# A change to a kernel

A Trainium2 kernel in raw Bass. Each change is traced through the code before it is run; then its result is given, and at the end why.

## The inputs

From the reference program:

~~~python
kernel_name = 'mk_cond_resid_d2_seqx_r2_2d6c65'
~~~

The reference program's inputs, by name, type and shape:

~~~text
x: float32 [16, 512, 512]
cond_1024: float32 [16, 512]
L0_cond_base_up: float32 [512, 512]
L0_cond_base_down: float32 [512, 512]
L0_cond_ln_gamma: float32 [512]
L0_cond_ln_beta: float32 [512]
L0_cond_W1: float32 [512, 512]
L0_cond_bias1: float32 [512]
L0_cond_W2: float32 [512, 16384]
L0_cond_bias2: float32 [16384]
L1_cond_Wx: float32 [512, 512]
L1_cond_Wh: float32 [512, 512]
L1_cond_b: float32 [512]
~~~

## The kernel

This version passes the check below. Parts that the changes do not touch are left out, as marked.

~~~python
from contextlib import ExitStack
import concourse.bass as bass
from concourse import mybir
P = 128
F32 = mybir.dt.float32
F32R = mybir.dt.float32r
BF16 = mybir.dt.bfloat16
U32 = mybir.dt.uint32
ALU = mybir.AluOpType
ACT = mybir.ActivationFunctionType
AX = mybir.AxisListType
RANK = 8
LN_EPS = 1e-5
PARTS = 3
GROUPS = 2
REPS = 2
HI, LO = 0, 1
PASSES = ((HI, HI), (HI, LO), (LO, HI))
BULK_BANKS = 6
BANK_XT = (0, 1, 3, 0)
BANK_Y = (2, 4, 1, 2)
BANK_U = 5
BANK_MID = (3, 4, 0, 1)
BANK_V = 2
BANK_OUT = (5, 3, 4, 0)
BANK_XW = (1, 2, 5, 3)
def portions(costs, slots):
    total, out, i, at = sum(costs), [], 0, 0.0
    for n in range(slots):
        first = i
        while i < len(costs) and at + costs[i] / 2 <= total * (n + 1) / slots:
            at += costs[i]
            i += 1
        out.append((first, i if n < slots - 1 else len(costs)))
    return out
def dense_items(kt, rank):
    main = [[(m, k, p) for k in range(kt) for p in range(len(PASSES))] for m in range(kt)]
    low = [[(m, g, -1 - w) for g in range(GROUPS) for w in (HI, LO)] for m in range(kt)]
    if rank:
        items = main[0] + main[1][:6] + low[0] + main[1][6:] + low[1]
    else:
        items = main[0][:9] + main[1][:9] + main[0][9:] + main[1][9:]
    for m in range(2, kt):
        items += main[m] + (low[m] if rank else [])
    return items
SLOT_XT = (0, 4)
SLOT_Y = (1, 5)
SLOT_U = (2, 6)
SLOT_MID = (6, 14)
SLOT_V = (14, 16)
SLOT_OUT = (16, 24)
SLOT_XW = (24, 32)
def build(nc: bass.Bass, x, cond, down, up, gamma, beta, w1, bias1, w2, bias2, wx, wh, b, y):
    B, T, D = x.shape
    KT = D // P
    TC = 512 // B
    NC = T // TC
    HT = KT // 2
    COLS = B * TC
    JB = P // TC
    JT = B // JB
    GB = B // GROUPS
    GC = GB * TC
    QUARTER = D * RANK
    W2C = P * RANK
    assert COLS == 512 and GB * RANK * REPS == P and NC % 2 == 0 and KT == JT == 4 and TC == 32
    with ExitStack() as ctx:
        def sb(name, shape, dt=F32):
            return ctx.enter_context(nc.sbuf_tensor(name, shape, dt))
        def psum(name, shape, dt=F32):
            return ctx.enter_context(nc.psum_tensor(name, shape, dt))
        def sem(name):
            return ctx.enter_context(nc.semaphore(name))
        down_s = sb("down_s", [P, 2, KT, D], F32R)
        up_s = sb("up_s", [P, 2, KT, D], F32R)
        wx_s = sb("wx_s", [P, 2, KT, D], F32R)
        wh_s = sb("wh_s", [P, PARTS, KT, D], BF16)
        a2_s = sb("a2_s", [P, 2, KT, GROUPS, P], F32R)
        b1_s = sb("b1_s", [P, 2, KT, GROUPS, P], F32R)
        b2_s = sb("b2_s", [P, 2, GROUPS, D], F32R)
        a1_s = sb("a1_s", [P, 2, GROUPS, D], F32R)
        RING = 5
        work = sb("work", [P, RING + 1, KT * 512])
        x1 = work[:, 0:2, :].rearrange("p s (k n) -> p s k n", k=KT)
        xw = work[:, 2:4, :].rearrange("p s (k n) -> p s k n", k=KT)
        xn = work[:, 4, :].rearrange("p (j n) -> p j n", j=JT)
        yn = work[:, 5, :].rearrange("p (j n) -> p j n", j=JT)
        stage = sb("stage", [P, 2, KT, D])
        act_s = sb("act_s", [P, 2, KT, COLS], F32R)
        mid_s = sb("mid_s", [P, 2, KT, COLS], F32R)
        gel = sb("gel", [P, 2, COLS])
        rank = sb("rank", [P, COLS])
# ... lines 93 to 110 left out
        vT = sb("vT", [P, 4, KT])
# ... lines 112 to 114 left out
        R = [rec[:, f, 0:HT * 4 * B].rearrange("p (m j b) -> p m j b", m=HT, j=4) for f in range(2)]
        bulk = psum("bulk", [P, BULK_BANKS, 512])
# ... lines 117 to 142 left out
        h0_done = sem("h0_done")
        y_tr = sem("y_tr")
        x_tr = sem("x_tr")
        u_mm = sem("u_mm")
        mid_mm = sem("mid_mm")
        v_mm = sem("v_mm")
        out_mm = sem("out_mm")
        xw_mm = sem("xw_mm")
        rec_mm = sem("rec_mm")
        y_done = sem("y_done")
        xhi_done = sem("xhi_done")
        xlo_done = sem("xlo_done")
        rank_sel = sem("rank_sel")
        rank_rnd = sem("rank_rnd")
        rank_done = sem("rank_done")
        gel_done = sem("gel_done")
        mid_done = sem("mid_done")
        x1_part = sem("x1_part")
        x1_done = sem("x1_done")
        x1hi_done = sem("x1hi_done")
        x1lo_done = sem("x1lo_done")
        xw_done = sem("xw_done")
        z_done = sem("z_done")
        tanh_done = sem("tanh_done")
        rem_done = sem("rem_done")
        h_done = sem("h_done")
        xw_placed = sem("xw_placed")
        sum_done = sem("sum_done")
        w2_v = w2.rearrange("(k p) n -> p k n", p=P)
        W2_TILES = [(q, dt) for q in (2, 3, 1, 0) for dt in range(KT)]
        def need(eng, s, n):
            if not isinstance(n, int) or n > 0:
                eng.wait_ge(s, n)
        def dma_x(eng, c, j):
            for i in range(JB):
                eng.dma_start(xn[i * TC:(i + 1) * TC, j, :],
                              x[j * JB + i, bass.ds(c * TC, TC), :]).then_inc(x_in[j], 16)
        block = ctx.enter_context(nc.Block())
        def plan(rank, slots):
            items = dense_items(KT, rank)
            parts = portions([1 if p >= 0 else 0.5 for _, _, p in items], slots[1] - slots[0])
            ends = {max(i for i, it in enumerate(items) if it[0] == m): m for m in range(KT)}
            starts = {min(i for i, it in enumerate(items) if it[0] == m): m for m in range(KT)}
            at = {m: slots[0] + next(n for n, (a, z) in enumerate(parts) if a <= i < z) for i, m in ends.items()}
            return items, parts, starts, ends, at
        MID, OUT, XW = plan(True, SLOT_MID), plan(True, SLOT_OUT), plan(False, SLOT_XW)
        MID_AT, OUT_AT, XW_AT = MID[-1], OUT[-1], XW[-1]
        def tile_at(at, t):
            return [m for m in range(KT) if at[m] == t]
        def run_chunks(eng, chunk):
            chunk(-1, 0, recur=False, y_on=False)
            chunk(0, 0, y_on=False)
            with eng.Fori(0, (NC - 2) // 2) as i:
                chunk(i * 2 + 1, 1)
                chunk(i * 2 + 2, 0)
            chunk(NC - 1, 1, bulk_on=False)
            chunk(NC, 0, recur=False, bulk_on=False)
        @block.sync
        def _(sp):
            sp.dma_start(cn[:, 0, :], cond).then_inc(cond_in, 16)
            for v, vec in enumerate((gamma, beta, bias1, b)):
                sp.dma_start(vecs[v * KT:(v + 1) * KT, :], vec.rearrange("(k p) -> k p", p=P)).then_inc(vec_in, 16)
            for q in range(4):
                sp.dma_start(bias2T[:, q], bias2[q * QUARTER:(q + 1) * QUARTER].rearrange(
                    "(k p r) -> p k r", p=P, r=RANK)).then_inc(small_in, 16)
            sp.dma_start(work[:, RING - 1, :].rearrange("p (k n) -> p k n", k=KT),
                         w1.rearrange("(k p) n -> p k n", p=P)).then_inc(w1_in, 16)
            def load_w2(n):
                q, dt = W2_TILES[n // 2]
                if n == RING - 1:
                    sp.wait_ge(hT_mm, 1)
                if n >= RING:
                    sp.wait_ge(row_mm, n - RING + 1)
                c0 = q * QUARTER + dt * W2C + n % 2 * 512
                sp.dma_start(work[:, n % RING, :].rearrange("p (k n) -> p k n", k=KT),
                             w2_v[:, :, c0:c0 + 512]).then_inc(w2_in[n % RING], 16)
            for n in range(RING - 1):
                load_w2(n)
            for n, w in enumerate((down, up)):
                sp.dma_start(stage[:, n], w.rearrange("(k p) n -> p k n", p=P)).then_inc(stage_in[n], 16)
            for n in range(RING - 1, 2 * RING):
                load_w2(n)
            for n, w in enumerate((wx, wh)):
                if n == 0:
                    sp.wait_ge(stage_used, 1)
                else:
                    sp.wait_ge(up_tr, KT)
                sp.dma_start(stage[:, n], w.rearrange("(k p) n -> p k n", p=P)).then_inc(stage_in[n], 16)
            for n in range(2 * RING, 2 * len(W2_TILES)):
                load_w2(n)
            sp.wait_ge(row_mm, 2 * len(W2_TILES) - 2)
            for j in range(JT):
                dma_x(sp, 0, j)
            def next_x(c):
                sp.wait_ge(x_tr, c * KT)
                for j in range(JT):
                    dma_x(sp, c, j)
            def store_y(c):
                for j in range(JT):
                    sp.wait_ge(y_done, c * JT + j + 1)
                    for i in range(JB):
                        sp.dma_start(y[j * JB + i, bass.ds(c * TC, TC), :],
                                     yn[i * TC:(i + 1) * TC, j, :]).then_inc(y_out[j], 16)
            next_x(1)
            next_x(2)
            with sp.Fori(0, NC - 3) as c:
                next_x(c + 3)
                store_y(c)
            for c in range(NC - 3, NC):
                store_y(c)
            for j in range(JT):
                sp.wait_ge(y_out[j], 16 * JB * NC)
        @block.gpsimd
        def _(pool):
            nc.gpsimd.memset(ident[:], 0.0).then_inc(pool_set, 1)
            nc.gpsimd.memset(mask_b[:], 1.0).then_inc(pool_set, 1)
            pool.wait_ge(pool_set, 2)
            nc.gpsimd.affine_select(out=ident[:], in_=ident[:], compare_op=ALU.not_equal, fill=1.0, base=0,
                                    pattern=[[-1, P]], channel_multiplier=1).then_inc(pool_set, 1)
            for rep in range(REPS):
                m = mask_b[:, rep, :]
                base = -rep * GB * RANK
                nc.gpsimd.affine_select(out=m, in_=m, compare_op=ALU.is_ge, fill=0.0, base=base,
                                        pattern=[[-RANK, GB]], channel_multiplier=1).then_inc(pool_set, 1)
                pool.wait_ge(pool_set, 4 + 2 * rep)
                nc.gpsimd.affine_select(out=m, in_=m, compare_op=ALU.is_ge, fill=0.0, base=RANK - 1 - base,
                                        pattern=[[RANK, GB]], channel_multiplier=-1).then_inc(pool_set, 1)
            def chunk(c, par, recur=True, bulk_on=True, y_on=True):
                if not recur:
                    return
                for t in range(TC):
                    n = c * TC + t
                    if t == 0:
                        need(pool, x1lo_done, (c + 1) * KT)
                    pool.wait_ge(tanh_done, 2 * n + 2)
                    xs = x1[:, par].rearrange("p k (b t) -> p k b t", t=TC)[:, :, :, t]
                    nc.gpsimd.tensor_tensor(xs, xs, hf[:, t % 4], ALU.add).then_inc(sum_done, 1)
            run_chunks(pool, chunk)
        @block.scalar
        def _(act):
            act.wait_ge(chain, 5)
            nc.scalar.activation(ln[:, 4:5], ln[:, 3:4], ACT.Sqrt).then_inc(sqrt_done, 1)
            act.wait_ge(hT_mm, 1)
            act.wait_ge(vT_done, 1)
            for m in range(KT):
                last = nc.scalar.activation(hT[:, m, :], bulk[:, 1, m * B:(m + 1) * B], ACT.Gelu,
                                            bias=vT[:, 2, m:m + 1])
            last.then_inc(hT_done, 1)
            for n in range(2 * len(W2_TILES)):
                act.wait_ge(row_mm, n + 1)
                if n >= 4:
                    act.wait_ge(fac_mm, n // 2 - 1)
                nc.scalar.copy(wrow[:, n // 2 % 2, n % 2 * 512:n % 2 * 512 + 512],
                               bulk[0:B, 2 + n % 2, :]).then_inc(row_done, 1)
            def place(par, t, f):
                nc.scalar.activation(R[f][:, :, 3, :],
                                     xw[:, par].rearrange("p k (b t) -> p k b t", t=TC)[:, f * HT:(f + 1) * HT, :, t],
                                     ACT.Copy).then_inc(xw_placed, 1)
            def chunk(c, par, recur=True, bulk_on=True, y_on=True):
                nxt, np_ = c + 1, 1 - par if recur else par
                for t in range(TC):
                    for f in range(2) if recur else ():
                        n = c * TC + t
                        half = slice(f * HT, (f + 1) * HT)
                        act.wait_ge(z_done, 2 * n + f + 1)
                        nc.scalar.activation(hs[:, half, 0, :], z[:, half], ACT.Tanh)
                        if f == 0 and not (isinstance(n, int) and n < 4):
                            act.wait_ge(sum_done, n - 3)
                        nc.scalar.activation(hf[:, t % 4, half], z[:, half], ACT.Tanh).then_inc(tanh_done, 1)
                        if t + 1 < TC:
                            place(par, t + 1, f)
                    if bulk_on and SLOT_XT[0] <= t < SLOT_XT[1]:
                        k = t - SLOT_XT[0]
                        act.wait_ge(x_tr, nxt * KT + k + 1)
                        if k == 0:
                            need(act, xw_mm, nxt * KT)
                        nc.scalar.copy(act_s[:, HI, k], bulk[:, BANK_XT[k], :]).then_inc(xhi_done, 1)
                    if y_on and SLOT_Y[0] <= t < SLOT_Y[1]:
                        j = t - SLOT_Y[0]
                        act.wait_ge(y_tr, (c - 1) * JT + j + 1)
                        nc.scalar.copy(yn[:, j, :], bulk[:, BANK_Y[j], :]).then_inc(y_done, 1)
                    if y_on and recur and t == TC - 1:
                        for j in range(JT):
                            act.wait_ge(y_out[j], 16 * JB * c)
                    if not bulk_on:
                        continue
                    for m in tile_at(MID_AT, t):
                        act.wait_ge(mid_mm, nxt * KT + m + 1)
                        need(act, mid_done, nxt * KT + m - 1)
                        if m == 0:
                            need(act, out_mm, nxt * KT)
                        nc.scalar.activation(gel[:, m % 2], bulk[:, BANK_MID[m], :], ACT.Gelu)
                        nc.scalar.activation(mid_s[:, HI, m], bulk[:, BANK_MID[m], :],
                                             ACT.Gelu).then_inc(gel_done, 1)
                    for m in tile_at(OUT_AT, t - 1):
                        act.wait_ge(x1_done, nxt * KT + m + 1)
                        nc.scalar.copy(act_s[:, HI, m], x1[:, np_, m]).then_inc(x1hi_done, 1)
                    for m in tile_at(XW_AT, t):
                        act.wait_ge(xw_mm, nxt * KT + m + 1)
                        nc.scalar.activation(xw[:, np_, m], bulk[:, BANK_XW[m], :], ACT.Identity,
                                             bias=vT[:, 3, m:m + 1]).then_inc(xw_done, 1)
                if bulk_on:
                    for f in range(2):
                        if recur:
                            act.wait_ge(z_done, 2 * TC * (c + 1) - 1 + f)
                        act.wait_ge(xw_done, nxt * KT + (f + 1) * HT)
                        place(np_, 0, f)
            run_chunks(act, chunk)
        @block.vector
        def _(dve):
            links = [0]
            def link(ins):
                links[0] += 1
                ins.then_inc(chain, 1)
                dve.wait_ge(chain, links[0])
            dve.wait_ge(cond_in, 16)
            link(nc.vector.tensor_reduce(ln[:, 0:1], cn[:, 0, :], AX.X, ALU.add))
            link(nc.vector.tensor_scalar(ln[:, 1:2], ln[:, 0:1], 1.0 / D, None, ALU.mult))
            link(nc.vector.tensor_scalar(cn[:, 1, :], cn[:, 0, :], ln[:, 1:2], None, ALU.subtract))
            link(nc.vector.tensor_tensor_reduce(out=gel[0:B, 0, :], in0=cn[:, 1, :], in1=cn[:, 1, :], scale=1.0,
                                                scalar=0.0, op0=ALU.mult, op1=ALU.add, accum_out=ln[:, 2:3]))
            link(nc.vector.tensor_scalar(ln[:, 3:4], ln[:, 2:3], 1.0 / D, LN_EPS, ALU.mult, ALU.add))
            dve.wait_ge(sqrt_done, 1)
            link(nc.vector.reciprocal(ln[:, 5:6], ln[:, 4:5]))
            link(nc.vector.tensor_scalar(ln[:, 6:7], ln[:, 5:6], ln[:, 5:6], ln[:, 3:4], ALU.mult, ALU.mult))
            link(nc.vector.tensor_scalar(ln[:, 7:8], ln[:, 6:7], -0.5, 1.5, ALU.mult, ALU.add))
            link(nc.vector.tensor_scalar(ln[:, 6:7], ln[:, 7:8], ln[:, 5:6], None, ALU.mult))
            link(nc.vector.tensor_scalar(cn[:, 1, :], cn[:, 1, :], ln[:, 6:7], None, ALU.mult))
            dve.wait_ge(vec_tr, 1)
            nc.vector.tensor_copy(vT[:], bulk[:, 2, 0:4 * KT].rearrange("p (v k) -> p v k", v=4)).then_inc(vT_done, 1)
            dve.wait_ge(cond_tr, 1)
            dve.wait_ge(vT_done, 1)
            dve.wait_ge(small_in, 64)
            for k in range(KT):
                last = nc.vector.tensor_scalar(cT[:, k, :], bulk[:, 0, k * B:(k + 1) * B], vT[:, 0, k:k + 1],
                                               vT[:, 1, k:k + 1], ALU.mult, ALU.add)
            last.then_inc(cT_done, 1)
            h0 = bulk[:, 0, KT * B:2 * KT * B].rearrange("p (k b) -> p k b", k=KT)
# ... lines 381 to 394 left out
            def split(dst, n):
                link(nc.vector.tensor_copy(dst[:, HI], stage[:, n]))
                nc.vector.tensor_tensor(dst[:, LO], stage[:, n], dst[:, HI].bitcast(F32),
                                        ALU.subtract).then_inc(stage_used, 1)
            def factor(n):
# ... lines 400 to 414 left out
                else:
                    dst = (a1_s if q == 0 else b2_s)[:, :, :, dt * P:(dt + 1) * P]
                    src = bulk[:, 4 + n % 2, 0:GROUPS * P].rearrange("p (g n) -> p g n", g=GROUPS)
                    dve.wait_ge(fac_tr, (n % 8) - 3 if n < 8 else (n - 12) + 5)
                link(nc.vector.tensor_copy(dst[:, HI], src))
                nc.vector.tensor_tensor(dst[:, LO], src, dst[:, HI].bitcast(F32), ALU.subtract).then_inc(fac_split, 1)
            dve.wait_ge(stage_in[0], 16)
            split(down_s, 0)
# ... lines 423 to 430 left out
            dve.wait_ge(stage_in[0], 32)
            split(wx_s, 0)
            for n in range(4, 6):
                factor(n)
# ... lines 435 to 440 left out
            link(nc.vector.tensor_tensor(wh_s[:, 2], stage[:, 1], wh_s[:, 1], ALU.subtract))
            for n in range(8, len(W2_TILES)):
                factor(n)
            def chunk(c, par, recur=True, bulk_on=True, y_on=True):
                nxt, np_ = c + 1, 1 - par if recur else par
                for t in range(TC):
                    if recur:
                        n = c * TC + t
                        for f in range(2):
                            dve.wait_ge(rec_mm, 2 * n + f + 1)
                            nc.vector.tensor_reduce(z[:, f * HT:(f + 1) * HT], R[f].rearrange("p m j b -> p m b j"),
                                                    AX.X, ALU.add).then_inc(z_done, 1)
                        for f in range(2):
                            half = slice(f * HT, (f + 1) * HT)
                            dve.wait_ge(tanh_done, 2 * n + f + 1)
                            nc.vector.tensor_tensor(hs[:, half, 1, :], hf[:, t % 4, half], hs[:, half, 0, :],
                                                    ALU.subtract)
                            nc.vector.tensor_tensor(hrem[:, half], hf[:, t % 4, half], hs[:, half, 0, :],
                                                    ALU.subtract).then_inc(rem_done, 1)
                            dve.wait_ge(rem_done, 2 * n + f + 1)
                            nc.vector.tensor_tensor(hs[:, half, 2, :], hrem[:, half], hs[:, half, 1, :],
                                                    ALU.subtract).then_inc(h_done, 1)
                    if not bulk_on:
                        continue
                    if SLOT_XT[0] <= t < SLOT_XT[1]:
                        k = t - SLOT_XT[0]
                        dve.wait_ge(xhi_done, nxt * KT + k + 1)
                        nc.vector.tensor_tensor(act_s[:, LO, k], bulk[:, BANK_XT[k], :],
                                                act_s[:, HI, k].bitcast(F32), ALU.subtract).then_inc(xlo_done, 1)
                    for e, last_slot, mm, bank in ((0, SLOT_U[1] - 1, u_mm, BANK_U), (1, SLOT_V[1] - 1, v_mm, BANK_V)):
                        if t == last_slot:
                            dve.wait_ge(mm, nxt + 1)
                            nc.vector.tensor_copy(seen[:], bulk[:, bank, 0:1])
                            nc.vector.copy_predicated(rank[:], mask[:], bulk[:, bank, :]).then_inc(rank_sel, 1)
                        if t == last_slot + 1:
                            dve.wait_ge(rank_sel, 2 * nxt + e + 1)
                            nc.vector.tensor_copy(rank_hi[:], rank[:]).then_inc(rank_rnd, 1)
                            dve.wait_ge(rank_rnd, 2 * nxt + e + 1)
                            if e == 0:
                                need(dve, out_mm, nxt * KT)
                            else:
                                dve.wait_ge(mid_mm, (nxt + 1) * KT)
                            nc.vector.scalar_tensor_tensor(out=rank_s[:], in0=rank_hi[:].bitcast(F32),
                                                           scalar=negsel[:, 0:1], in1=rank[:], op0=ALU.mult,
                                                           op1=ALU.add).then_inc(rank_done, 1)
                    for m in tile_at(MID_AT, t - 1):
                        dve.wait_ge(gel_done, nxt * KT + m + 1)
                        nc.vector.tensor_tensor(mid_s[:, LO, m], gel[:, m % 2], mid_s[:, HI, m].bitcast(F32),
                                                ALU.subtract).then_inc(mid_done, 1)
                    for m in tile_at(OUT_AT, t):
                        dve.wait_ge(out_mm, nxt * KT + m + 1)
                        if m == 0:
                            need(dve, y_tr, c * JT)
                        nc.vector.scalar_tensor_tensor(out=x1[:, np_, m], in0=act_s[:, LO, m].bitcast(F32), scalar=2.0,
                                                       in1=bulk[:, BANK_OUT[m], :], op0=ALU.mult,
                                                       op1=ALU.add).then_inc(x1_part, 1)
                        dve.wait_ge(x1_part, nxt * KT + m + 1)
                        nc.vector.scalar_tensor_tensor(out=x1[:, np_, m], in0=act_s[:, HI, m].bitcast(F32), scalar=2.0,
                                                       in1=x1[:, np_, m], op0=ALU.mult,
                                                       op1=ALU.add).then_inc(x1_done, 1)
                    for m in tile_at(OUT_AT, t - 1):
                        dve.wait_ge(x1hi_done, nxt * KT + m + 1)
                        nc.vector.tensor_tensor(act_s[:, LO, m], x1[:, np_, m], act_s[:, HI, m].bitcast(F32),
                                                ALU.subtract).then_inc(x1lo_done, 1)
            run_chunks(dve, chunk)
        @block.tensor
        def _(pe):
# ... lines 508 to 535 left out
            def turn(n):
                pe.wait_ge(fac_done, n + 1)
                if n >= 2:
                    pe.wait_ge(fac_split, n - 1)
                for g in range(GROUPS):
                    last = nc.tensor.transpose(bulk[:, 4 + n % 2, g * P:(g + 1) * P],
                                               fac[:, n % 2, g].rearrange("p e b r -> p (e b r)"), ident[:])
                last.then_inc(fac_tr, 1)
            def spread(n):
                pe.wait_ge(row_done, 2 * n + 2)
                if n >= 2:
                    pe.wait_ge(fac_done, n - 1)
                wv = wrow[:, n % 2, :].rearrange("b (d r) -> b d r", r=RANK)
                for r in range(RANK):
                    last = nc.tensor.transpose(bulk[:, n % 2, r * B:(r + 1) * B], wv[:, :, r], ident[0:B, 0:B])
                last.then_inc(fac_mm, 1)
# ... lines 552 to 566 left out
            turn(len(W2_TILES) - 1)
            pe.wait_ge(fac_split, len(W2_TILES))
            def rank_in(out_bank, fac_s, src, k):
                for g in range(GROUPS):
                    for p, (a, w) in enumerate(PASSES):
                        last = nc.tensor.matmul(bulk[:, out_bank, g * GC:(g + 1) * GC], fac_s[:, w, k, g, :],
                                                src[:, a, k, g * GC:(g + 1) * GC], start=(k == g == p == 0),
                                                stop=(k == KT - 1 and p == len(PASSES) - 1), skip_group_check=True)
                return last
            def dense(stage_plan, i, banks, w_s, src, rank_f, done):
                items, _, starts, ends, _ = stage_plan
                m, k, p = items[i]
                if p >= 0:
                    a, w = PASSES[p]
                    mm = nc.tensor.matmul(bulk[:, banks[m], :], w_s[:, w, k, m * P:(m + 1) * P], src[:, a, k, :],
                                          start=(i in starts), stop=(i in ends), skip_group_check=True)
                else:
                    mm = nc.tensor.matmul(bulk[:, banks[m], k * GC:(k + 1) * GC],
                                          rank_f[:, -1 - p, k, m * P:(m + 1) * P], rank_s[:, k * GC:(k + 1) * GC],
                                          start=False, stop=(i in ends), skip_group_check=True)
                if i in ends:
                    mm.then_inc(done, 1)
            def quadrant(fo, fi):
                for m in range(HT):
                    for k in range(fi * HT, (fi + 1) * HT):
                        for q in range(PARTS):
                            n = fo * HT + m
                            last = nc.tensor.matmul(R[fo][:, m, 0:PARTS, :], wh_s[:, q, k, n * P:(n + 1) * P],
                                                    hs[:, k, :, :], start=(m == k == q == 0),
                                                    stop=(k == KT - 1 and q == PARTS - 1), skip_group_check=True)
                return last
            def chunk(c, par, recur=True, bulk_on=True, y_on=True):
                nxt, np_ = c + 1, 1 - par if recur else par
                for t in range(TC):
                    if recur:
                        n = c * TC + t
                        need(pe, h_done, 2 * n - 1)
                        pe.wait_ge(xw_placed, 2 * n + 1)
                        quadrant(0, 0)
                        pe.wait_ge(xw_placed, 2 * n + 2)
                        quadrant(1, 0)
                        need(pe, h_done, 2 * n)
                        quadrant(0, 1).then_inc(rec_mm, 1)
                        quadrant(1, 1).then_inc(rec_mm, 1)
                    if bulk_on and SLOT_XT[0] <= t < SLOT_XT[1]:
                        k = t - SLOT_XT[0]
                        if k == 1:
                            need(pe, xw_done, nxt * KT - 3)
                        if k == 2:
                            need(pe, xw_done, nxt * KT)
                        if k == 3:
                            pe.wait_ge(xlo_done, nxt * KT + 1)
                        for j in range(JT):
                            if k == 0:
                                pe.wait_ge(x_in[j], 16 * JB * (nxt + 1))
                            last = nc.tensor.transpose(bulk[:, BANK_XT[k], j * P:(j + 1) * P],
                                                       xn[:, j, k * P:(k + 1) * P], ident[:])
                        last.then_inc(x_tr, 1)
                    if y_on and SLOT_Y[0] <= t < SLOT_Y[1]:
                        j = t - SLOT_Y[0]
                        if j == 0:
                            pe.wait_ge(sum_done, c * TC)
                            if recur:
                                pe.wait_ge(xw_done, c * KT + 2)
                        if j == 2 and bulk_on:
                            pe.wait_ge(xlo_done, nxt * KT + 2)
                        if j == 3:
                            pe.wait_ge(y_done, (c - 1) * JT + 1)
                        for k in range(KT):
                            last = nc.tensor.transpose(bulk[:, BANK_Y[j], k * P:(k + 1) * P],
                                                       x1[:, 1 - par, k, j * P:(j + 1) * P], ident[:])
                        last.then_inc(y_tr, 1)
                    if not bulk_on:
                        continue
                    if SLOT_U[0] <= t < SLOT_U[1]:
                        k = t - SLOT_U[0]
                        pe.wait_ge(xlo_done, nxt * KT + k + 1)
                        last = rank_in(BANK_U, a2_s, act_s, k)
                        if k == KT - 1:
                            last.then_inc(u_mm, 1)
                    if SLOT_MID[0] <= t < SLOT_MID[1]:
                        for i in range(*MID[1][t - SLOT_MID[0]]):
                            m, _, p = MID[0][i]
                            if i in MID[2] and m in (1, 3) and y_on:
                                pe.wait_ge(y_done, (c - 1) * JT + (2 if m == 1 else 3))
                            if p == -1 and m == 0:
                                pe.wait_ge(rank_done, 2 * nxt + 1)
                            dense(MID, i, BANK_MID, down_s, act_s, b2_s, mid_mm)
                    if SLOT_V[0] <= t < SLOT_V[1]:
                        if t == SLOT_V[0] and y_on:
                            pe.wait_ge(y_done, c * JT)
                        for k in (2 * (t - SLOT_V[0]), 2 * (t - SLOT_V[0]) + 1):
                            pe.wait_ge(mid_done, nxt * KT + k + 1)
                            last = rank_in(BANK_V, b1_s, mid_s, k)
                        if t == SLOT_V[1] - 1:
                            last.then_inc(v_mm, 1)
                    if SLOT_OUT[0] <= t < SLOT_OUT[1]:
                        for i in range(*OUT[1][t - SLOT_OUT[0]]):
                            m, _, p = OUT[0][i]
                            if i == 0:
                                pe.wait_ge(rank_sel, 2 * nxt + 1)
                            if p == -1 and m == 0:
                                pe.wait_ge(rank_done, 2 * nxt + 2)
                            dense(OUT, i, BANK_OUT, up_s, mid_s, a1_s, out_mm)
                    if SLOT_XW[0] <= t < SLOT_XW[1]:
                        for i in range(*XW[1][t - SLOT_XW[0]]):
                            m, k, p = XW[0][i]
                            if p == 0 and m == 0:
                                pe.wait_ge(x1lo_done, nxt * KT + k + 1)
                            dense(XW, i, BANK_XW, wx_s, act_s, None, xw_mm)
            run_chunks(pe, chunk)
_INS = ["x", "cond_1024", "L0_cond_base_down", "L0_cond_base_up", "L0_cond_ln_gamma", "L0_cond_ln_beta", "L0_cond_W1",
        "L0_cond_bias1", "L0_cond_W2", "L0_cond_bias2", "L1_cond_Wx", "L1_cond_Wh", "L1_cond_b"]
def kernel(**inputs):
    import numpy as _np
    import concourse.bacc as _bacc
    from concourse import mybir as _mybir
    from concourse.bass_utils import run_bass_kernel_spmd as _run
    nc = _bacc.Bacc("TRN2", target_bir_lowering=False, num_devices=1)
    arrays, args = {}, []
    for name in _INS:
        a = _np.ascontiguousarray(inputs[name])
        arrays[f"in_{name}_dram"] = a
        args.append(nc.dram_tensor(f"in_{name}_dram", a.shape, _mybir.dt.from_np(a.dtype), kind="ExternalInput").ap())
    out = nc.dram_tensor("out_0_dram", inputs["x"].shape, _mybir.dt.float32, kind="ExternalOutput").ap()
    build(nc, *args, out)
    r = _run(nc, [arrays], core_ids=[0])
    return r.results[0]["out_0_dram"]
~~~

## The check

Each version is built for the chip and then run in the instruction-level simulator with its race detector on. The run must end, and the outputs must be finite and agree with the reference within bounds. A version can fail by a data race, a semaphore race, a deadlock, NaN or inf, wrong values, a read of memory that it has not written, or a refusal by the build. The simulator fills memory that was never written with NaN and refuses most reads of bytes that still belong to an earlier tile.

## Change 1, to the kernel above

~~~diff
--- before.py
+++ after.py
@@ -17,21 +17,21 @@
 HI, LO = 0, 1
 PASSES = ((HI, HI), (HI, LO), (LO, HI))
 BULK_BANKS = 6
-BANK_XT = (0, 1, 3, 0)
-BANK_Y = (2, 4, 1, 2)
-BANK_U = 5
-BANK_MID = (3, 4, 0, 1)
-BANK_V = 2
-BANK_OUT = (5, 3, 4, 0)
-BANK_XW = (1, 2, 5, 3)
-def portions(costs, slots):
+BANK_XT = (0, 1, 3, 4)
+BANK_Y = (2, 5, 0, 1)
+BANK_U = 2
+BANK_MID = (3, 4, 5, 0)
+BANK_V = 1
+BANK_OUT = (2, 3, 4, 5)
+BANK_XW = (0, 1, 2, 3)
+def portions(costs, shares):
     total, out, i, at = sum(costs), [], 0, 0.0
-    for n in range(slots):
-        first = i
-        while i < len(costs) and at + costs[i] / 2 <= total * (n + 1) / slots:
+    for n in range(len(shares)):
+        first, end = i, total * sum(shares[:n + 1]) / sum(shares)
+        while i < len(costs) and at + costs[i] / 2 <= end:
             at += costs[i]
             i += 1
-        out.append((first, i if n < slots - 1 else len(costs)))
+        out.append((first, i if n < len(shares) - 1 else len(costs)))
     return out
 def dense_items(kt, rank):
     main = [[(m, k, p) for k in range(kt) for p in range(len(PASSES))] for m in range(kt)]
@@ -43,13 +43,15 @@
     for m in range(2, kt):
         items += main[m] + (low[m] if rank else [])
     return items
-SLOT_XT = (0, 4)
-SLOT_Y = (1, 5)
-SLOT_U = (2, 6)
-SLOT_MID = (6, 14)
-SLOT_V = (14, 16)
-SLOT_OUT = (16, 24)
-SLOT_XW = (24, 32)
+XT_SLOT = (0, 0, 1, 1)
+Y_SLOT = (0, 1, 2, 2)
+U_SLOT = (2, 3, 3, 4)
+V_SLOT = (14, 14, 15, 15)
+MID_SLOTS = (4, (0.5,) + (1,) * 9)
+OUT_SLOTS = (16, (1,) * 9)
+XW_SLOTS = (25, (1,) * 6 + (0.7,))
+XLO_AT = (0, 0, 1, 2)
+XALL_AT = (3, 5, 6, 7)
 def build(nc: bass.Bass, x, cond, down, up, gamma, beta, w1, bias1, w2, bias2, wx, wh, b, y):
     B, T, D = x.shape
     KT = D // P
@@ -157,7 +159,7 @@
         rank_done = sem("rank_done")
         gel_done = sem("gel_done")
         mid_done = sem("mid_done")
-        x1_part = sem("x1_part")
+        x_all = sem("x_all")
         x1_done = sem("x1_done")
         x1hi_done = sem("x1hi_done")
         x1lo_done = sem("x1lo_done")
@@ -178,14 +180,15 @@
                 eng.dma_start(xn[i * TC:(i + 1) * TC, j, :],
                               x[j * JB + i, bass.ds(c * TC, TC), :]).then_inc(x_in[j], 16)
         block = ctx.enter_context(nc.Block())
-        def plan(rank, slots):
+        def plan(rank, first, shares):
             items = dense_items(KT, rank)
-            parts = portions([1 if p >= 0 else 0.5 for _, _, p in items], slots[1] - slots[0])
+            parts = portions([1 if p >= 0 else 0.5 for _, _, p in items], shares)
             ends = {max(i for i, it in enumerate(items) if it[0] == m): m for m in range(KT)}
             starts = {min(i for i, it in enumerate(items) if it[0] == m): m for m in range(KT)}
-            at = {m: slots[0] + next(n for n, (a, z) in enumerate(parts) if a <= i < z) for i, m in ends.items()}
-            return items, parts, starts, ends, at
-        MID, OUT, XW = plan(True, SLOT_MID), plan(True, SLOT_OUT), plan(False, SLOT_XW)
+            at = {m: first + next(n for n, (a, z) in enumerate(parts) if a <= i < z) for i, m in ends.items()}
+            by_slot = {first + n: range(*part) for n, part in enumerate(parts)}
+            return items, by_slot, starts, ends, at
+        MID, OUT, XW = plan(True, *MID_SLOTS), plan(True, *OUT_SLOTS), plan(False, *XW_SLOTS)
         MID_AT, OUT_AT, XW_AT = MID[-1], OUT[-1], XW[-1]
         def tile_at(at, t):
             return [m for m in range(KT) if at[m] == t]
@@ -309,16 +312,16 @@
                         if f == 0 and not (isinstance(n, int) and n < 4):
                             act.wait_ge(sum_done, n - 3)
                         nc.scalar.activation(hf[:, t % 4, half], z[:, half], ACT.Tanh).then_inc(tanh_done, 1)
-                        if t + 1 < TC:
-                            place(par, t + 1, f)
-                    if bulk_on and SLOT_XT[0] <= t < SLOT_XT[1]:
-                        k = t - SLOT_XT[0]
+                    for f in range(2) if recur and t + 1 < TC else ():
+                        if t == 0 and f == 1:
+                            act.wait_ge(xw_done, (c + 1) * KT)
+                        place(par, t + 1, f)
+                    for k in tile_at(XT_SLOT, t) if bulk_on else ():
                         act.wait_ge(x_tr, nxt * KT + k + 1)
                         if k == 0:
                             need(act, xw_mm, nxt * KT)
                         nc.scalar.copy(act_s[:, HI, k], bulk[:, BANK_XT[k], :]).then_inc(xhi_done, 1)
-                    if y_on and SLOT_Y[0] <= t < SLOT_Y[1]:
-                        j = t - SLOT_Y[0]
+                    for j in tile_at(Y_SLOT, t - 1) if y_on else ():
                         act.wait_ge(y_tr, (c - 1) * JT + j + 1)
                         nc.scalar.copy(yn[:, j, :], bulk[:, BANK_Y[j], :]).then_inc(y_done, 1)
                     if y_on and recur and t == TC - 1:
@@ -338,15 +341,26 @@
                         act.wait_ge(x1_done, nxt * KT + m + 1)
                         nc.scalar.copy(act_s[:, HI, m], x1[:, np_, m]).then_inc(x1hi_done, 1)
                     for m in tile_at(XW_AT, t):
+                        if m == KT - 1:
+                            continue
                         act.wait_ge(xw_mm, nxt * KT + m + 1)
                         nc.scalar.activation(xw[:, np_, m], bulk[:, BANK_XW[m], :], ACT.Identity,
                                              bias=vT[:, 3, m:m + 1]).then_inc(xw_done, 1)
                 if bulk_on:
-                    for f in range(2):
-                        if recur:
-                            act.wait_ge(z_done, 2 * TC * (c + 1) - 1 + f)
-                        act.wait_ge(xw_done, nxt * KT + (f + 1) * HT)
-                        place(np_, 0, f)
+                    if recur:
+                        act.wait_ge(z_done, 2 * TC * (c + 1) - 1)
+                    act.wait_ge(xw_done, nxt * KT + KT - 1)
+                    place(np_, 0, 0)
+                    if recur:
+                        act.wait_ge(z_done, 2 * TC * (c + 1))
+                    m = KT - 1
+                    nc.scalar.activation(R[1][:, 0:HT - 1, 3, :], xw[:, np_].rearrange(
+                        "p k (b t) -> p k b t", t=TC)[:, HT:m, :, 0], ACT.Copy)
+                    act.wait_ge(xw_mm, nxt * KT + KT)
+                    nc.scalar.activation(R[1][:, HT - 1, 3, :], bulk[:, BANK_XW[m], :].rearrange(
+                        "p (b t) -> p b t", t=TC)[:, :, 0], ACT.Identity, bias=vT[:, 3, m:m + 1]).then_inc(xw_placed, 1)
+                    nc.scalar.activation(xw[:, np_, m], bulk[:, BANK_XW[m], :], ACT.Identity,
+                                         bias=vT[:, 3, m:m + 1]).then_inc(xw_done, 1)
             run_chunks(act, chunk)
         @block.vector
         def _(dve):
@@ -462,12 +476,11 @@
                                                     ALU.subtract).then_inc(h_done, 1)
                     if not bulk_on:
                         continue
-                    if SLOT_XT[0] <= t < SLOT_XT[1]:
-                        k = t - SLOT_XT[0]
+                    for k in tile_at(XLO_AT, t):
                         dve.wait_ge(xhi_done, nxt * KT + k + 1)
                         nc.vector.tensor_tensor(act_s[:, LO, k], bulk[:, BANK_XT[k], :],
                                                 act_s[:, HI, k].bitcast(F32), ALU.subtract).then_inc(xlo_done, 1)
-                    for e, last_slot, mm, bank in ((0, SLOT_U[1] - 1, u_mm, BANK_U), (1, SLOT_V[1] - 1, v_mm, BANK_V)):
+                    for e, last_slot, mm, bank in ((0, U_SLOT[-1], u_mm, BANK_U), (1, V_SLOT[-1], v_mm, BANK_V)):
                         if t == last_slot:
                             dve.wait_ge(mm, nxt + 1)
                             nc.vector.tensor_copy(seen[:], bulk[:, bank, 0:1])
@@ -483,20 +496,21 @@
                             nc.vector.scalar_tensor_tensor(out=rank_s[:], in0=rank_hi[:].bitcast(F32),
                                                            scalar=negsel[:, 0:1], in1=rank[:], op0=ALU.mult,
                                                            op1=ALU.add).then_inc(rank_done, 1)
+                    for k in tile_at(XALL_AT, t):
+                        if k == 0:
+                            need(dve, y_tr, c * JT)
+                        dve.wait_ge(xlo_done, nxt * KT + k + 1)
+                        nc.vector.tensor_tensor(x1[:, np_, k], act_s[:, HI, k].bitcast(F32),
+                                                act_s[:, LO, k].bitcast(F32), ALU.add).then_inc(x_all, 1)
                     for m in tile_at(MID_AT, t - 1):
                         dve.wait_ge(gel_done, nxt * KT + m + 1)
                         nc.vector.tensor_tensor(mid_s[:, LO, m], gel[:, m % 2], mid_s[:, HI, m].bitcast(F32),
                                                 ALU.subtract).then_inc(mid_done, 1)
                     for m in tile_at(OUT_AT, t):
                         dve.wait_ge(out_mm, nxt * KT + m + 1)
-                        if m == 0:
-                            need(dve, y_tr, c * JT)
-                        nc.vector.scalar_tensor_tensor(out=x1[:, np_, m], in0=act_s[:, LO, m].bitcast(F32), scalar=2.0,
+                        dve.wait_ge(x_all, nxt * KT + m + 1)
+                        nc.vector.scalar_tensor_tensor(out=x1[:, np_, m], in0=x1[:, np_, m], scalar=2.0,
                                                        in1=bulk[:, BANK_OUT[m], :], op0=ALU.mult,
-                                                       op1=ALU.add).then_inc(x1_part, 1)
-                        dve.wait_ge(x1_part, nxt * KT + m + 1)
-                        nc.vector.scalar_tensor_tensor(out=x1[:, np_, m], in0=act_s[:, HI, m].bitcast(F32), scalar=2.0,
-                                                       in1=x1[:, np_, m], op0=ALU.mult,
                                                        op1=ALU.add).then_inc(x1_done, 1)
                     for m in tile_at(OUT_AT, t - 1):
                         dve.wait_ge(x1hi_done, nxt * KT + m + 1)
@@ -608,72 +622,65 @@
                         need(pe, h_done, 2 * n)
                         quadrant(0, 1).then_inc(rec_mm, 1)
                         quadrant(1, 1).then_inc(rec_mm, 1)
-                    if bulk_on and SLOT_XT[0] <= t < SLOT_XT[1]:
-                        k = t - SLOT_XT[0]
-                        if k == 1:
-                            need(pe, xw_done, nxt * KT - 3)
+                    for k in tile_at(XT_SLOT, t) if bulk_on else ():
+                        if k == 0:
+                            need(pe, xw_done, nxt * KT - 2)
                         if k == 2:
                             need(pe, xw_done, nxt * KT)
-                        if k == 3:
-                            pe.wait_ge(xlo_done, nxt * KT + 1)
                         for j in range(JT):
                             if k == 0:
                                 pe.wait_ge(x_in[j], 16 * JB * (nxt + 1))
                             last = nc.tensor.transpose(bulk[:, BANK_XT[k], j * P:(j + 1) * P],
                                                        xn[:, j, k * P:(k + 1) * P], ident[:])
                         last.then_inc(x_tr, 1)
-                    if y_on and SLOT_Y[0] <= t < SLOT_Y[1]:
-                        j = t - SLOT_Y[0]
+                    for j in tile_at(Y_SLOT, t) if y_on else ():
                         if j == 0:
                             pe.wait_ge(sum_done, c * TC)
                             if recur:
-                                pe.wait_ge(xw_done, c * KT + 2)
-                        if j == 2 and bulk_on:
-                            pe.wait_ge(xlo_done, nxt * KT + 2)
-                        if j == 3:
-                            pe.wait_ge(y_done, (c - 1) * JT + 1)
+                                pe.wait_ge(xw_done, c * KT + 3)
+                        if j >= 2 and bulk_on:
+                            pe.wait_ge(xlo_done, nxt * KT + j - 1)
                         for k in range(KT):
                             last = nc.tensor.transpose(bulk[:, BANK_Y[j], k * P:(k + 1) * P],
                                                        x1[:, 1 - par, k, j * P:(j + 1) * P], ident[:])
                         last.then_inc(y_tr, 1)
                     if not bulk_on:
                         continue
-                    if SLOT_U[0] <= t < SLOT_U[1]:
-                        k = t - SLOT_U[0]
+                    for k in tile_at(U_SLOT, t):
+                        if k == 0 and y_on:
+                            pe.wait_ge(y_done, (c - 1) * JT + 1)
                         pe.wait_ge(xlo_done, nxt * KT + k + 1)
                         last = rank_in(BANK_U, a2_s, act_s, k)
                         if k == KT - 1:
                             last.then_inc(u_mm, 1)
-                    if SLOT_MID[0] <= t < SLOT_MID[1]:
-                        for i in range(*MID[1][t - SLOT_MID[0]]):
-                            m, _, p = MID[0][i]
-                            if i in MID[2] and m in (1, 3) and y_on:
-                                pe.wait_ge(y_done, (c - 1) * JT + (2 if m == 1 else 3))
-                            if p == -1 and m == 0:
-                                pe.wait_ge(rank_done, 2 * nxt + 1)
-                            dense(MID, i, BANK_MID, down_s, act_s, b2_s, mid_mm)
-                    if SLOT_V[0] <= t < SLOT_V[1]:
-                        if t == SLOT_V[0] and y_on:
+                    for i in MID[1].get(t, ()):
+                        m, _, p = MID[0][i]
+                        if i in MID[2] and m in (2, 3) and y_on:
+                            pe.wait_ge(y_done, (c - 1) * JT + m)
+                        if p == -1 and m == 0:
+                            pe.wait_ge(rank_done, 2 * nxt + 1)
+                        dense(MID, i, BANK_MID, down_s, act_s, b2_s, mid_mm)
+                    for k in tile_at(V_SLOT, t):
+                        if k == 0 and y_on:
                             pe.wait_ge(y_done, c * JT)
-                        for k in (2 * (t - SLOT_V[0]), 2 * (t - SLOT_V[0]) + 1):
-                            pe.wait_ge(mid_done, nxt * KT + k + 1)
-                            last = rank_in(BANK_V, b1_s, mid_s, k)
-                        if t == SLOT_V[1] - 1:
+                        pe.wait_ge(mid_done, nxt * KT + k + 1)
+                        last = rank_in(BANK_V, b1_s, mid_s, k)
+                        if k == KT - 1:
                             last.then_inc(v_mm, 1)
-                    if SLOT_OUT[0] <= t < SLOT_OUT[1]:
-                        for i in range(*OUT[1][t - SLOT_OUT[0]]):
-                            m, _, p = OUT[0][i]
-                            if i == 0:
-                                pe.wait_ge(rank_sel, 2 * nxt + 1)
-                            if p == -1 and m == 0:
-                                pe.wait_ge(rank_done, 2 * nxt + 2)
-                            dense(OUT, i, BANK_OUT, up_s, mid_s, a1_s, out_mm)
-                    if SLOT_XW[0] <= t < SLOT_XW[1]:
-                        for i in range(*XW[1][t - SLOT_XW[0]]):
-                            m, k, p = XW[0][i]
-                            if p == 0 and m == 0:
-                                pe.wait_ge(x1lo_done, nxt * KT + k + 1)
-                            dense(XW, i, BANK_XW, wx_s, act_s, None, xw_mm)
+                    for i in OUT[1].get(t, ()):
+                        m, _, p = OUT[0][i]
+                        if i == 0:
+                            pe.wait_ge(rank_sel, 2 * nxt + 1)
+                        if p == -1 and m == 0:
+                            pe.wait_ge(rank_done, 2 * nxt + 2)
+                        dense(OUT, i, BANK_OUT, up_s, mid_s, a1_s, out_mm)
+                    for i in XW[1].get(t, ()):
+                        m, k, p = XW[0][i]
+                        if i in XW[2] and m == 1:
+                            pe.wait_ge(rank_sel, 2 * nxt + 2)
+                        if p == 0 and m == 0:
+                            pe.wait_ge(x1lo_done, nxt * KT + k + 1)
+                        dense(XW, i, BANK_XW, wx_s, act_s, None, xw_mm)
             run_chunks(pe, chunk)
 _INS = ["x", "cond_1024", "L0_cond_base_down", "L0_cond_base_up", "L0_cond_ln_gamma", "L0_cond_ln_beta", "L0_cond_W1",
         "L0_cond_bias1", "L0_cond_W2", "L0_cond_bias2", "L1_cond_Wx", "L1_cond_Wh", "L1_cond_b"]
~~~

### Trace

1. Hunks in order.
- Bank tables: five of the six bulk banks are reassigned; bank 3 keeps its uses.
- `portions` takes weights. Slot tables become per-tile (`XT_SLOT`, `Y_SLOT`, `U_SLOT`, `V_SLOT`) or weighted (`MID_SLOTS`, `OUT_SLOTS`, `XW_SLOTS`). `XLO_AT` and `XALL_AT` are new.
- Semaphore `x1_part` becomes `x_all`. `plan` returns a slot dictionary.
- ACT: `place` moves after both tanhs, y copies run one slot late, and xw tile 3 is evacuated at chunk end, partly straight from PSUM into `R[1]`.
- DVE: x = HI+LO is written early to `x1`, with one final op.
- PE: new waits per bank.

2. Plans by hand.
- MID: cost 56 over 9.5 shares, 5.895 each. Tile ends have midpoints 19.75, 27.75, 41.75 and 55.75, giving `MID_AT` = 7, 9, 11, 13.
- OUT: 6.222 per slot, giving 19, 20, 22, 24.
- XW: 48/6.7 = 7.164, boundaries at items 7, 14, 21, 29, 36, 43, 48. Ends 20, 23, 35, 47 give 27, 28, 29, 31. Every item is covered, and the five-way unpacking in `dense` still fits.

3. Banks at the chunk head. XT 0 and 1 write banks 0 and 1, last used by XW 0 and 1. `need(pe, xw_done, nxt * KT - 2)` covers both tiles. XT 2 takes bank 3 (XW 3), covered by `xw_done, nxt * KT`. XT 3 takes bank 4, last read by DVE for OUT 2; PE already passed all four `x1lo_done` waits in XW, which follow those reads.
In chunk -1 the negative counts are skipped. PE has then waited on `fac_split` for all factors and on `row_done` in `spread`. The setup code is partly left out, but these printed waits cover the factor banks and row banks.

4. Y banks (2,5,0,1).
- j=0, bank 2, held XW 2: `xw_done, c * KT + 3` is exactly that tile.
- j=1, bank 5, held OUT 3: ordered by `x1lo_done`.
- j=2 and 3, banks 0 and 1, held XT 0 and 1: `xlo_done, nxt * KT + j - 1` gives +1 and +2, and each xlo follows its xhi.
Does removing the j==3 `y_done` wait expose the last two chunks, where bulk is off? Chunk NC writes bank 2 after `sum_done >= NC*TC`. That needs the final `tanh_done`, which ACT issues after the y copies of chunk NC-1. The Trainium skill states ACT is strict FIFO, so the reads are finished. Closed there.

5. Bulk middle.
- U in bank 2 waits `y_done` +1; XW 2 was covered at XT 2.
- MID 0 and 1 in banks 3 and 4 follow the U tile k=3 in slot 4, which waited on all four xlo. MID 2 in bank 5 waits y +2, and MID 3 in bank 0 waits y +3, matching j=1 and j=2.
- V in bank 1 waits `y_done, c * JT`, covering j=3.
- OUT 0 in bank 2 waits `rank_sel` 2nxt+1. OUT 1, 2, 3 in banks 3, 4, 5 replace MID 0, 1, 2, whose gelu reads precede the `mid_done` waits of V.
- XW 0 in bank 0 replaces MID 3, likewise covered. XW 1 in bank 1 starts at item 9 and waits `rank_sel` 2nxt+2, the V read. XW 2 and 3 in banks 2 and 3 start at items 24 and 36, after item 18 waited on x1lo k=3, so the OUT reads are over.
No bank × quadrant pair is left open, including ACT against DVE: each xlo waits for the matching xhi.

6. Can the early `x1[:, np_, k]` write hit live data? Chunk c transposes y from `x1[:, 1 - par]`, the same half. At k=0 DVE waits `y_tr, c * JT`, and chunk c's four y tiles bring the count to (c-1)*4+4. For c=1 this is 4. Pool's adds to that half precede those transposes through `sum_done`. Chunk 0 writes half 1, not yet a y source. Chunk -1 writes half 0, formerly the W2 ring: the x_tr→xhi→xlo chain follows PE's last ring reads. Half 1 follows too.

7. Is act_s still x then? x_all runs at t=3, 5, 6, 7, each after `xlo_done` k+1. The overwrites by x1hi come at t=20, 21, 23, 25 after `x1_done`, itself after `x_all`. Value: (HI+LO)*2+bank equals the former 2*LO+bank+2*HI up to rounding. The read-modify-write of `x1` has its `x_all` wait; x1lo waits `x1hi_done`, after `x1_done`. Operands are float32 SBUF plus at most one PSUM input, which VectorE may take.

8. ACT chunk end. `R[1][:, 0:HT - 1, 3, :]` and xw slice `HT:m` = 2:3 both have shape [P,1,B]. `xw_done >= nxt*KT+3` covers tile 2 (and 0, 1 for `place(np_, 0, 0)`). The z waits are 2*TC*(c+1)-1 for half 0 and 2*TC*(c+1) for half 1, the last z reads of each R bank. `xw_mm, nxt*KT+4` guards the PSUM read of bank 3. The t=0 column is read with stride TC=32 over 16 batches, with the same Identity and bias as the full tile. `xw_placed` sits on the second R write, with the first ahead of it on a FIFO engine, so two increments per step remain. Source and destination in PSUM are float32, legal for ScalarE.
Next chunk, `place(par, 1, 1)` reads tile 3 after `xw_done >= (c+1)*KT`, the final activation's increment. For c=0 the count is 4, supplied by chunk -1. Later places follow that wait. The f=0 place needs only tiles 0 and 1, already waited.

9. Does moving `place` behind both tanhs form a cycle? PE step n+1 waits `xw_placed` 2n+3. ACT reaches it after the second tanh of step n, which needs rec_mm 2n+2, already issued by PE for step n. DVE likewise needs only the tanhs. No cycle.

10. Other waits.
- t=0: PE XT 0 and 1, ACT copies, DVE xlo 0 and 1; Y 0 needs Pool's finished previous chunk.
- t=1: XT 2 and 3 need xw tile 3, issued at ACT's previous chunk end before its t=0. ACT copies those, then y 0.
- t=2: PE Y 2 and 3 need DVE t=0 work; U 0 needs ACT's y 0 at t=1.
- t=3: U 1 and 2 need xlo 2 and 3 from t=1 and 2; DVE x_all 0 needs y_tr from PE t=2.
- t=4/5: u_mm, then rank_done; MID low items begin in slot 7.
- V slot 14 needs mid tiles 0 and 1 (DVE 8, 10). Slot 15 needs 2 and 3 (DVE 12, 14).
- rank_done for OUT is made at DVE t=16 and used at slot 18.
- XW slot 25 needs x1lo 0–2, made by t=23. Item 18 in slot 27 needs x1lo 3 from t=25.
Producers always sit in an earlier slot, or ahead in the same one. At t=31 ACT skips tile 3 and waits for its matmuls after the loop, which PE issues without needing ACT's end.

11. Rank and mid buffers. `rank_s` for U waits on the previous `out_mm`, and for V on `mid_mm`, both retained. ACT's first gelu still waits `out_mm, nxt * KT` before overwriting `mid_s`. `gel` keeps its `mid_done` wait. XT's act_s write keeps `xw_mm, nxt * KT`. No printed use of `x1_part` or old SLOT names remains.

12. Weighing: no fault was found. The riskiest new access is the direct PSUM-to-`R[1]` write at chunk end, closed by `act.wait_ge(xw_mm, nxt * KT + KT)` and the preceding z wait; next is the early x1 write, closed by `need(dve, y_tr, c * JT)`. The forecast is a pass, with residual risk in the race detector's view of ordering through strict FIFO engines, such as the final-chunk bank 2 reuse.

Verdict before the run: it passes the check (chance of passing: 86 in 100).

### Result

The version passed the check.

## Why change 1 passed

A near version failed with a data race:

~~~text
RaceCondition: Single-core race (core 0)
READ(work) without proper synchronization with prior op WRITE(work) which is Activation instruction #60, but this READ is only synchronized with Activation instructions through #59.
Prior Instruction I-1253 : ACT Activation out=[dt.float32@work_set+5632:[[12288, 128], [1, 512]]] in=[dt.float32@bulk_set+1536:[[3072, 128], [1, 512]], dt.float32@vT_set+15:[[16, 128], [1, 1]], 1, 0] func=ActivationFunctionType.Identity  update:S[xw_done]++1
[cut]
~~~

From that version to this one:

~~~diff
--- before.py
+++ after.py
@@ -314,4 +314,6 @@
                         nc.scalar.activation(hf[:, t % 4, half], z[:, half], ACT.Tanh).then_inc(tanh_done, 1)
                     for f in range(2) if recur and t + 1 < TC else ():
+                        if t == 0 and f == 1:
+                            act.wait_ge(xw_done, (c + 1) * KT)
                         place(par, t + 1, f)
                     for k in tile_at(XT_SLOT, t) if bulk_on else ():
~~~

The easiest place to break was the late evacuation of xw tile 3. At chunk end, ACT first writes `R[1]` straight from PSUM with `.then_inc(xw_placed, 1)`. Only after that does it write the full tile `xw[:, np_, m]` with `.then_inc(xw_done, 1)`.

The next chunk's step 0 is released by `xw_placed`, so PE, DVE and the tanhs can all run without anything having waited on that last write. Then `place(par, t + 1, f)` with t = 0 and f = 1 reads tiles 2 and 3.

The added `act.wait_ge(xw_done, (c + 1) * KT)` is the only printed wait that orders this read. For c = 0 it waits for 4, which chunk -1 supplies.

The near version lacks that wait. Its message names the write: `work_set+5632` is 2 × 2048 + 1536, so xw half 0, tile 3, read from bank 3 (`bulk_set+1536`). It is Activation #60, while the read is synchronized only through #59, likely the `xw_placed` write just before it. The message does not print the reader; it is likely `place(0, 1, 1)` of chunk 0.

The message states that the read lacked synchronization with the earlier write. If the reader is that `place`, it is on ACT like the write, and the rule is that a read on the same engine needs its own synchronization too. The repair, one ACT wait ahead of that `place`, bears this out.

On a chip. No chip run of this version is shown, and a pass in the simulator leaves that open.

The trace in hindsight. The forecast was right. Step 8 decided it: it names `xw_done >= (c+1)*KT` as the guard of `place(par, 1, 1)` and counts 4 for c = 0, though step 12 ranks other accesses as riskier.

Step 10 is false where it says "U 1 and 2 need xlo 2 and 3 from t=1 and 2". They wait for counts 2 and 3, and `XLO_AT = (0, 0, 1, 2)` produces these at t = 0 and t = 1. The conclusion stands, since both precede slot 3.

Step 3 rests partly on left-out setup lines. The pass settles, for the checker, step 12's doubt about bank 2 reuse ordered through ACT's FIFO.

To carry over. When the last write of a buffer is moved behind the increment that releases the next step, find the first later read, on the same engine too, and check that a wait with the right count, or an explicit drain, covers that write.
